# A change to a kernel

A Trainium2 kernel in Tile for eight cores. Each change is traced through the code before it is run; then its result is given, and at the end why.

## The inputs

From the reference program:

~~~python
kernel_name = 'mk_flamingo_gated_d1_seqx_r8_bae4a1'
~~~

The reference program's inputs, by name, type and shape, before any split over the cores:

~~~text
x: bfloat16 [8, 128, 256]
ctx_2048: bfloat16 [8, 128, 256]
g_xattn: bfloat16 [1]
g_ffn: bfloat16 [1]
L0_xattn_ssm_kernel: bfloat16 [16, 256]
L0_xattn_D: bfloat16 [16]
L0_ffn_w_gate: bfloat16 [1024, 256]
L0_ffn_w_up: bfloat16 [1024, 256]
L0_ffn_w_down: bfloat16 [256, 1024]
~~~

## The kernel

This version passes the check below.

~~~python
import concourse.bass as bass
from concourse import mybir
from concourse.libnrt import PhysicalAddress, get_dma_mask_from_physical
from concourse.masks import make_identity
from concourse.replica_groups import logical_to_physical_core_id
BF = mybir.dt.bfloat16
F16 = mybir.dt.float16
F32 = mybir.dt.float32
U16 = mybir.dt.uint16
ALU = mybir.AluOpType
ACT = mybir.ActivationFunctionType
AX = mybir.AxisListType
WOFF = 130.0
AOFF = 1536.0
EPS = 1e-5
def input_shard_spec():
    ax = ("core_a", "core_b", "hbm")
    return {
        "x": (None, ax, None),
        "ctx_2048": (None, ax, None),
        "L0_xattn_ssm_kernel": (ax, None),
        "L0_xattn_D": (ax,),
    }
def kernel(tc, ins, outs):
    with tc.sbuf_pool(name="sb", bufs=1) as sb, \
            tc.psum_pool(name="psA", bufs=4) as psA, \
            tc.psum_pool(name="psT", bufs=2) as psT, \
            tc.psum_pool(name="psB", bufs=1) as psB:
        with tc.manual_schedule():
            y, every, col, cc = body(tc, ins, sb, psA, psT, psB)
        finish(tc, outs[0], y, every, col, cc)
def body(tc, ins, sb, psA, psT, psB):
    nc = tc.nc
    V, S, G, T = nc.vector, nc.scalar, nc.gpsimd, nc.tensor
    def st(shape, dt, name):
        return sb.tile(shape, dt, name=name)
    kp = st([1, 384], BF, "kp")
    xr = st([128, 256], BF, "xr")
    kr = st([128, 256], BF, "kr")
    gg = st([128, 4], BF, "gg")
    M = st([128, 2, 256], BF, "M")
    wT = [st([128, 2, 1024], BF, "wgT"), st([128, 2, 1024], BF, "wuT"), st([128, 8, 256], BF, "wdT")]
    wnames = ["L0_ffn_w_gate", "L0_ffn_w_up", "L0_ffn_w_down"]
    ident = st([128, 128], BF, "ident")
    wsrc = st([128, 256], BF, "wsrc")
    cst = st([128, 7], F32, "cst")
    wu_ = st([128, 1], F32, "wu_")
    mask = st([128, 128], BF, "mask")
    kern = ins["L0_xattn_ssm_kernel"]
    kern0 = kern[:, :]
    kap = kp[:, :]
    nc.sync.dma_start(out=xr[:], in_=ins["x"][:, :, :].rearrange("b m l -> m b l"))
    G.dma_start(out=kr[:], in_=ins["ctx_2048"][:, :, :].rearrange("b m l -> m b l"))
    V.memset(cst[:, 0:1], -0.5)
    V.memset(kp[:, 0:128], 0.0)
    V.memset(wsrc[:], 0.0)
    V.memset(mask[:], 1.0)
    S.activation(wu_[:], cst[:, 0:1], ACT.Sigmoid)
    S.dma_start(out=kp[0:1, 128:384], in_=kern[0:1, :])
    nc.sync.dma_start(out=gg[:, 2:4], in_=ins["L0_xattn_D"][:].partition_broadcast(128))
    mr = st([128, 256], BF, "mr")
    G.dma_start(out=mr[:], in_=bass.AP(kern0.tensor, kern0.offset + 129, [[1, 128], [1, 256]]))
    make_identity(nc, ident[:])
    G.affine_select(out=mask[:], in_=mask[:], compare_op=ALU.is_ge, fill=0.0, base=0,
                    pattern=[[1, 128]], channel_multiplier=-1)
    G.dma_start(out=gg[:, 0:1], in_=ins["g_xattn"][:].partition_broadcast(128))
    def load_w(k, hf):
        n = 128 if k == 2 else 512
        nc.sync.dma_start_transpose(out=wT[k][:, :, hf * n:(hf + 1) * n],
                                    in_=ins[wnames[k]][hf * n:(hf + 1) * n, :])
    load_w(0, 0)
    identh = st([128, 128], F16, "identh")
    ones = st([128, 128], F32, "ones")
    negc = st([128, 1], BF, "negc")
    tg = st([128, 2], F32, "tg")
    C = st([128, 2, 257], BF, "C")
    Dd = st([128, 128], BF, "Dd")
    xch = st([128, 128], BF, "xch")
    V.memset(cst[:, 1:2], -WOFF)
    V.memset(cst[:, 2:3], -AOFF)
    V.memset(cst[:, 3:4], AOFF)
    V.memset(cst[:, 4:5], WOFF)
    V.memset(cst[:, 5:6], -1.0)
    V.memset(cst[:, 6:7], EPS / 2)
    V.memset(negc[:], -WOFF)
    V.memset(ones[:], 1.0 / 262144.0)
    V.memset(C[:], -1.0 / 256.0)
    V.memset(C[:, :, 256:257], 1.0 / 256.0)
    misc = psB.tile([128, 16], F32, name="misc")
    def warm(n, cols=128):
        wrm = psA.tile([128, 512], F32, name="Y", tag="Y")
        for _ in range(n):
            T.matmul(wrm[:, 0:cols], lhsT=wsrc[:, 0:128], rhs=wsrc[:, 0:cols], start=True, stop=True)
    warm(8, 256)
    s6 = st([128, V.BN_STATS_DIM], F32, "s6")
    mv1 = st([128, V.BN_AGGR_DIM], F32, "mv1")
    rs1 = st([128, 1], F32, "rs1")
    rt1 = st([128, 1], F32, "rt1")
    kT = st([128, 2, 128], BF, "kT")
    xTr = st([128, 2, 128], BF, "xTr")
    qT = st([128, 2, 128], BF, "qT")
    qn = st([128, 256], BF, "qn")
    kv = st([128, 2, 2, 8, 8, 8], BF, "kv")
    def c_diag(lb):
        V.tensor_tensor(out=C[:, lb, lb * 128:(lb + 1) * 128], in0=C[:, lb, lb * 128:(lb + 1) * 128], in1=ident[:], op=ALU.add)
    V.tensor_copy(identh[:], ident[:])
    V.bn_stats(s6[:], xr[:])
    c_diag(0)
    V.bn_aggr(mv1[:], s6[:])
    c_diag(1)
    V.tensor_tensor(out=kp[0:1, 128:129], in0=kp[0:1, 128:129], in1=gg[0:1, 2:3], op=ALU.add)
    load_w(0, 1)
    for k in range(1, 3):
        for hf in range(2):
            load_w(k, hf)
    V.tensor_scalar(out=rt1[:], in0=mv1[:, 1:2], scalar1=EPS, scalar2=None, op0=ALU.add)
    G.tensor_tensor(out=rs1[:], in0=rt1[:], in1=cst[:, 0:1], op=ALU.pow)
    kTp = psT.tile([128, 2, 128], BF, name="tp", tag="tp")
    for s in range(2):
        T.transpose(kTp[:, s, :], kr[:, s * 128:(s + 1) * 128], ident[:])
    xTp = psT.tile([128, 2, 128], BF, name="tp", tag="tp")
    for s in range(2):
        T.transpose(xTp[:, s, :], xr[:, s * 128:(s + 1) * 128], ident[:])
    warm(2)
    S.copy(xch[:], ident[:, ::-1])
    dsc = st([128, 1], F32, "dsc")
    S.copy(dsc[:], gg[:, 3:4])
    S.activation(Dd[:], ident[:], ACT.Copy, scale=dsc[:])
    nc.scalar.dma_start(out=M[:, 0, :], in_=bass.AP(kap.tensor, kap.offset + 128, [list(kap.ap[0]), [-1, 128], [1, 256]]))
    Mp = psA.tile([128, 512], F32, name="Y", tag="Y")
    T.matmul(Mp[:, 0:256], lhsT=xch[:], rhs=mr[:], start=True, stop=False)
    V.tensor_copy(kT[:], kTp[:])
    T.matmul(Mp[:, 0:128], lhsT=ident[:], rhs=Dd[:], start=False, stop=True)
    warm(4)
    def mk_kv(E, s, h):
        a = kT[:, s, h * 64:(h + 1) * 64].rearrange("p (i b) -> p i b", i=8)
        E.tensor_tensor(
            out=kv[:, s, h], in0=a.unsqueeze(2).to_broadcast([128, 8, 8, 8]),
            in1=a.unsqueeze(1).to_broadcast([128, 8, 8, 8]), op=ALU.mult)
    x1 = psB.tile([128, 257], F32, name="x1")
    mk_kv(V, 0, 1)
    mk_kv(G, 0, 0)
    mk_kv(G, 1, 0)
    G.dma_start(out=gg[:, 1:2], in_=ins["g_ffn"][:].partition_broadcast(128))
    V.tensor_scalar(out=qn[:], in0=xr[:], scalar1=mv1[:, 0:1], scalar2=rs1[:], op0=ALU.subtract, op1=ALU.mult)
    V.tensor_tensor(out=M[:, 1, 0:128], in0=Mp[:, 0:128], in1=mask[:], op=ALU.mult)
    S.activation(tg[:, 0:1], gg[:, 0:1], ACT.Tanh)
    S.copy(M[:, 1, 128:256], Mp[:, 128:256])
    mk_kv(V, 1, 1)
    every = st([128, 8, 256], BF, "every")
    P = st([128, 2, 8, 2, 64], BF, "P")
    Y = {}
    def y_new(lb, h):
        Y[lb, h] = psA.tile([128, 8, 8, 8], F32, name="Y", tag="Y")
    def y_off(h, start):
        T.matmul(Y[1, h][:], lhsT=M[:, h, 128:256], rhs=kv[:, 0, h], start=start, stop=False)
    def y_m(lb, h, start=False):
        T.matmul(Y[lb, h][:], lhsT=M[:, h, 0:128], rhs=kv[:, lb, h], start=start, stop=True)
    y_new(0, 1)
    qTp = psT.tile([128, 2, 128], BF, name="tp", tag="tp")
    for s in range(2):
        T.transpose(qTp[:, s, :], qn[:, s * 128:(s + 1) * 128], ident[:])
    y_m(0, 1, True)
    y_new(1, 1)
    y_off(1, True)
    y_m(1, 1)
    y_new(0, 0)
    y_m(0, 0, True)
    y_new(1, 0)
    y_off(0, True)
    part = st([128, 6], F32, "part")
    junk = st([128, 2048], BF, "junk")
    junk2 = st([128, 256], BF, "junk2")
    wq = [st([128, 2, 1024], BF, "wgq"), st([128, 2, 1024], BF, "wuq"), st([128, 8, 256], BF, "wdq")]
    ws = [st([128, 1], F32, f"ws{k}") for k in range(3)]
    wi = [st([128, 1], F32, f"wi{k}") for k in range(3)]
    wv = [st([128, 2048], BF, f"wv{k}") for k in range(3)]
    wflat = [wT[k][:].rearrange("p a b -> p (a b)") for k in range(3)]
    qflat = [wq[k][:].rearrange("p a b -> p (a b)") for k in range(3)]
    def absum(k, hf):
        n = wT[k].shape[2] // 2
        a = wT[k][:, :, hf * n:(hf + 1) * n]
        o = junk[:, hf * 1024:(hf + 1) * 1024].rearrange("p (a b) -> p a b", a=a.shape[1])
        S.activation(o, a, ACT.Abs, accum_out=part[:, 2 * k + hf:2 * k + hf + 1])
    def tot_mm(k):
        T.matmul(misc[:, 2 * k:2 * k + 2], lhsT=ones[:], rhs=part[:, 2 * k:2 * k + 2], start=True, stop=True)
    def tot_scale(k):
        V.tensor_scalar(out=ws[k][:], in0=misc[:, 2 * k:2 * k + 1], scalar1=misc[:, 2 * k + 1:2 * k + 2], scalar2=EPS,
                        op0=ALU.add, op1=ALU.add)
    def tot_recip(k):
        V.reciprocal(wi[k][:], ws[k][:])
    def round_(k, E=None, lo=0, hi=2048):
        (E or V).tensor_scalar(out=wv[k][:, lo:hi], in0=wflat[k][:, lo:hi], scalar1=wi[k][:], scalar2=WOFF, op0=ALU.mult, op1=ALU.add)
    def clip_(k, E=None, c=None, n=None, w=None):
        o, i = wq[k][:], wv[k][:].rearrange("p (a b) -> p a b", a=2)
        if n is not None:
            o, i = o[:, :, n * 512:(n + 1) * 512], i[:, :, n * 512:(n + 1) * 512]
        if c is not None:
            o, i = o[:, c, :], i[:, c, :]
        if w is not None:
            o, i = o[:, w[0]:w[1]], i[:, w[0]:w[1]]
        (E or V).tensor_scalar(out=o, in0=i, scalar1=WOFF - 1, scalar2=WOFF + 1, op0=ALU.max, op1=ALU.min)
    def qmult(lb, h, i0=0, i1=8, src=None):
        q = qT[:, lb, h * 64:(h + 1) * 64].rearrange("p (i b) -> p i b", i=8)[:, i0:i1]
        V.tensor_tensor(out=P[:, lb, i0:i1, h, :].rearrange("p i (j b) -> p i j b", j=8),
                        in0=(src if src is not None else Y[lb, h])[:, i0:i1],
                        in1=q.unsqueeze(2).to_broadcast([128, i1 - i0, 8, 8]), op=ALU.mult)
    def x1_mm(lb, i0=0, i1=8, last=False):
        for i in range(i0, i1):
            T.matmul(x1[:], lhsT=P[:, lb, i].rearrange("p h x -> p (h x)"), rhs=C[:, lb, :],
                     start=False, stop=(last and i == i1 - 1))
    def x1_x():
        for s in range(2):
            T.matmul(x1[:], lhsT=xTr[:, s, :], rhs=C[:, s, :], start=(s == 0), stop=False)
    absum(0, 0)
    V.tensor_scalar(out=qT[:], in0=qTp[:], scalar1=tg[:, 0:1], scalar2=None, op0=ALU.mult)
    V.tensor_copy(xTr[:], xTp[:])
    x1_x()
    qmult(0, 1)
    qmult(1, 1, 0, 4)
    qmult(0, 0, 0, 4)
    y_m(1, 0)
    absum(0, 1)
    x1_mm(0, 0, 2)
    tot_mm(0)
    x1_mm(0, 2, 4)
    qmult(0, 0, 4, 8)
    x1_mm(0, 4, 7)
    qmult(1, 0, 0, 4)
    x1_mm(0, 7, 8)
    x1_mm(1, 0, 4)
    qmult(1, 1, 4, 8)
    tot_scale(0)
    qmult(1, 0, 4, 8)
    tot_recip(0)
    round_(0, G, 0, 1024)
    round_(0, V, 1024, 2048)
    x1_mm(1, 4, 8, last=True)
    absum(1, 0)
    absum(1, 1)
    rs2 = st([128, 1], F32, "rs2")
    ssq = st([128, 1], F32, "ssq")
    mean = st([128, 1], F32, "mean")
    x1s = st([128, 256], F32, "x1s")
    am = st([128, 1], F32, "am")
    am2 = st([128, 1], F32, "am2")
    a2 = st([128, 1], F32, "a2")
    xq = st([128, 256], F16, "xq")
    xT = st([128, 2, 128], BF, "xT")
    clip_(0, c=1, w=(0, 128))
    V.tensor_reduce(out=am[:], in_=x1[:, 0:256], axis=AX.X, op=ALU.max, apply_absolute_value=True)
    S.activation(tg[:, 1:2], gg[:, 1:2], ACT.Tanh)
    S.activation(junk2[:], x1[:, 0:256], ACT.Square, accum_out=ssq[:])
    warm(8)
    tot_mm(1)
    warm(12)
    clip_(0, c=1, w=(128, 384))
    V.tensor_scalar(out=am2[:], in0=am[:], scalar1=EPS ** 1.5, scalar2=1.0 / 127.0, op0=ALU.max, op1=ALU.mult)
    clip_(0, c=1, w=(384, 640))
    V.reciprocal(a2[:], am2[:])
    tot_scale(1)
    absum(2, 0)
    absum(2, 1)
    xqp = []
    for s in range(2):
        V.tensor_scalar(out=xq[:, s * 128:(s + 1) * 128], in0=x1[:, s * 128:(s + 1) * 128], scalar1=a2[:],
                        scalar2=AOFF, op0=ALU.mult, op1=ALU.add)
        xqp.append(psT.tile([128, 128], F16, name="tp", tag="tp"))
        T.transpose(xqp[s][:], xq[:, s * 128:(s + 1) * 128], identh[:])
    tot_recip(1)
    clip_(0, c=0, w=(0, 512))
    V.tensor_scalar(out=xT[:, 0, :], in0=xqp[0][:], scalar1=AOFF, scalar2=None, op0=ALU.subtract)
    clip_(0, c=1, w=(640, 768))
    V.tensor_scalar(out=xT[:, 1, :], in0=xqp[1][:], scalar1=AOFF, scalar2=None, op0=ALU.subtract)
    G.tensor_scalar(out=rs2[:], in0=ssq[:], scalar1=1.0 / 256.0, scalar2=EPS, op0=ALU.mult, op1=ALU.add)
    G.tensor_tensor(out=rs2[:], in0=rs2[:], in1=cst[:, 0:1], op=ALU.pow)
    fg = st([128, 1], F32, "fg")
    fu = st([128, 1], F32, "fu")
    fi = st([128, 1], F32, "fi")
    cu = st([128, 1], F32, "cu")
    bg = st([128, 1], F32, "bg")
    G.tensor_scalar(out=fg[:], in0=am2[:], scalar1=rs2[:], scalar2=ws[0][:], op0=ALU.mult, op1=ALU.mult)
    G.tensor_scalar(out=fu[:], in0=am2[:], scalar1=rs2[:], scalar2=ws[1][:], op0=ALU.mult, op1=ALU.mult)
    ng = psT.tile([128, 1], F32, name="tp", tag="tp")
    def round1(E, n):
        E.tensor_scalar(out=wv[1][:].rearrange("p (a b) -> p a b", a=2)[:, :, n * 512:(n + 1) * 512],
                        in0=wT[1][:, :, n * 512:(n + 1) * 512], scalar1=wi[1][:], scalar2=WOFF, op0=ALU.mult, op1=ALU.add)
    def clip1(lo, hi):
        V.tensor_scalar(out=wq[1][:, :, lo:hi], in0=wv[1][:].rearrange("p (a b) -> p a b", a=2)[:, :, lo:hi],
                        scalar1=WOFF - 1, scalar2=WOFF + 1, op0=ALU.max, op1=ALU.min)
    round1(G, 1)
    round1(V, 0)
    h = st([128, 1024], F16, "h")
    ha = st([128, 1024], F16, "ha")
    sig = st([128, 2, 512], F32, "sig")
    gps, ups = [], []
    hs = st([128, 1], F32, "hs")
    ah = st([128, 1], F32, "ah")
    fl = st([128, 1], F32, "fl")
    def ffn_mm(k, lo, hi, lst, mid=None, cs=(0, 1)):
        p = (psA if hi < 1024 or k == 0 else psT).tile([128, 512], F32, name="Y", tag="Y" if hi < 1024 or k == 0 else "tp")
        for j, c in enumerate(cs):
            T.matmul(p[:, 0:hi - lo], lhsT=xT[:, c, :], rhs=wq[k][:, c, lo:hi], start=(j == 0), stop=(j == 1))
            if mid and j == 0:
                mid()
        lst.append((p, lo, hi))
    def ng_mm():
        for c in range(2):
            T.matmul(ng[:], lhsT=xT[:, c, :], rhs=negc[:], start=(c == 0), stop=(c == 1))
    def gate(n):
        S.activation(sig[:, n, :], gps[n][0][:], ACT.Sigmoid, bias=bg[:], scale=fg[:])
    ffn_mm(0, 0, 512, gps, mid=ng_mm)
    V.tensor_scalar(out=bg[:], in0=ng[:], scalar1=fg[:], scalar2=None, op0=ALU.mult)
    gate(0)
    clip_(0, c=1, w=(768, 1024))
    clip_(0, c=0, w=(512, 1024))
    ffn_mm(0, 512, 1024, gps, cs=(1, 0))
    clip1(0, 256)
    clip1(256, 512)
    V.tensor_copy(cu[:], ng[:])
    V.reciprocal(fi[:], fu[:])
    clip1(512, 1024)
    gate(1)
    ffn_mm(1, 0, 256, ups)
    ffn_mm(1, 256, 512, ups)
    ffn_mm(1, 512, 1024, ups)
    tot_mm(2)
    G.tensor_scalar(out=fl[:], in0=fi[:], scalar1=EPS, scalar2=1.0 / 127.0, op0=ALU.mult, op1=ALU.mult)
    S.activation(junk2[:, 0:2], misc[:, 4:6], ACT.Identity, bias=cst[:, 6:7], accum_out=ws[2][:])
    G.tensor_tensor(out=wi[2][:], in0=ws[2][:], in1=cst[:, 5:6], op=ALU.pow)
    sflat = sig[:].rearrange("p a b -> p (a b)")
    for p, lo, hi in ups:
        V.scalar_tensor_tensor(out=h[:, lo:hi], in0=p[:, 0:hi - lo], scalar=cu[:], in1=sflat[:, lo:hi],
                               op0=ALU.add, op1=ALU.mult)
    S.activation(ha[:, 0:512], h[:, 0:512], ACT.Abs)
    S.copy(mean[:], x1[:, 256:257])
    S.activation(x1s[:], x1[:, 0:256], ACT.Identity, bias=mean[:])
    for q in (0, 1, 3):
        round_(2, G, q * 512, q * 512 + 512)
    for n in (1,):
        V.tensor_scalar(out=ha[:, n * 512:(n + 1) * 512].bitcast(U16), in0=h[:, n * 512:(n + 1) * 512].bitcast(U16),
                        scalar1=0x7FFF, scalar2=None, op0=ALU.bitwise_and)
    round_(2, V, 1024, 1536)
    V.tensor_scalar(out=ha[:], in0=ha[:], scalar1=1.0 / 127.0, scalar2=fl[:], op0=ALU.mult, op1=ALU.max, accum_out=hs[:])
    V.reciprocal(ah[:], hs[:])
    for q in (2, 0, 1, 3):
        S.activation(qflat[2][:, q * 512:q * 512 + 512], wv[2][:, q * 512:q * 512 + 512], ACT.Sign, bias=cst[:, 1:2])
    col = tc.collective(replica_groups=[list(range(8))], shared_outs=[every[:]], sems=1)
    cc = col.__enter__()
    c1 = st([128, 1], F32, "c1")
    c2 = st([128, 1], F32, "c2")
    c3 = st([128, 1], F32, "c3")
    G.tensor_tensor(out=c1[:], in0=fu[:], in1=ws[2][:], op=ALU.mult)
    G.tensor_tensor(out=c2[:], in0=c1[:], in1=tg[:, 1:2], op=ALU.mult)
    G.tensor_tensor(out=c3[:], in0=c2[:], in1=hs[:], op=ALU.mult)
    hq = st([128, 8, 128], F16, "hq")
    hT = st([128, 8, 128], BF, "hT")
    dn = psB.tile([128, 257], F32, name="x1")[:, 0:256]
    for lo, hi in ((4, 6), (0, 2), (2, 4), (6, 8)):
        V.tensor_scalar(out=hq[:, lo:hi, :].rearrange("p a b -> p (a b)"), in0=h[:, lo * 128:hi * 128], scalar1=ah[:],
                        scalar2=AOFF, op0=ALU.mult, op1=ALU.add)
    warm(30)
    order = (4, 5, 0, 1, 2, 3, 6, 7)
    for lo in order[::2]:
        hp = psA.tile([128, 2, 128], F16, name="Y", tag="Y")
        for k in range(2):
            T.transpose(hp[:, k, :], hq[:, lo + k, :], identh[:])
        V.tensor_scalar(out=hT[:, lo:lo + 2, :], in0=hp[:], scalar1=AOFF, scalar2=None, op0=ALU.subtract)
    for c in order:
        T.matmul(dn, lhsT=hT[:, c, :], rhs=wq[2][:, c, :], start=(c == 4), stop=(c == 7))
    y = st([128, 256], BF, "y")[:]
    V.scalar_tensor_tensor(out=y, in0=dn, scalar=c3[:], in1=x1s[:], op0=ALU.mult, op1=ALU.add)
    return y, every, col, cc
def finish(tc, out, y, every, col, cc):
    nc = tc.nc
    ov = out[:, :, :].rearrange("b (r m) l -> m b r l", r=8)
    (recv,) = cc.sems
    for arm in tc.SwitchCoreId([mybir.EngineType.Pool, mybir.EngineType.SP], n=128):
        me = arm.logical % 8
        cores = [PhysicalAddress.from_phys(logical_to_physical_core_id(arm.logical - me + r, 0), node_id=0)
                 for r in range(8)]
        masks = [get_dma_mask_from_physical(p.phys, cores[0].phys) for p in cores]
        cc.remote_dma(every[:, me, :], y, remote_sem=recv, pid=cores[0].pnc, routing_id=cores[0].rid,
                      dma_engine_mask=masks[me])
        if me == 0:
            cc.wait_inc(recv, sum(bin(m).count("1") for m in masks), acquire=[every[:]])
            nc.sync.dma_start(out=ov, in_=every[:])
    col.__exit__(None, None, None)
~~~

## The check

Each version is built for the chip and then run in the instruction-level simulator with its race detector on. The run must end, and the outputs must be finite and agree with the reference within bounds. A version can fail by a data race, a semaphore race, a deadlock, NaN or inf, wrong values, a read of memory that it has not written, or a refusal by the build. The simulator fills memory that was never written with NaN and refuses most reads of bytes that still belong to an earlier tile. Tile gives a tile its slot at its first write; tiles of one tag take their slots in the order in which the code first writes them, while other ready work may be reordered; a deadlock over slots is found when the kernel is built. The race detector takes semaphore waits and drains, with what follows from them, as order. Queue order serves between TensorE's matmuls and transposes, except in the row-tile case below; on another engine it does not order a compute instruction's write after an earlier compute instruction's read, whatever the distance. It also counts as data races, when nothing orders them, two engines on one PSUM bank and 32-partition quadrant, reads included; two matmuls from different row tiles of one tiling mode into one bank and quadrant; and two Pool instructions in which different Q7 cores both read or both write the same 16 partitions, the cores being counted from each operand's start partition. A wait on an engine's compute instruction covers its earlier compute instructions. Most reads of SBUF or PSUM bytes last written under another tensor's name are refused, padding included.

## Change 1, to the kernel above

~~~diff
--- before.py
+++ after.py
@@ -95,9 +95,10 @@
     s6 = st([128, V.BN_STATS_DIM], F32, "s6")
     mv1 = st([128, V.BN_AGGR_DIM], F32, "mv1")
     rs1 = st([128, 1], F32, "rs1")
-    rt1 = st([128, 1], F32, "rt1")
+    nm = st([128, 1], F32, "nm")
+    xc = st([128, 257], BF, "xc")
+    V.memset(xc[:, 256:257], 0.0)
     kT = st([128, 2, 128], BF, "kT")
-    xTr = st([128, 2, 128], BF, "xTr")
     qT = st([128, 2, 128], BF, "qT")
     qn = st([128, 256], BF, "qn")
     kv = st([128, 2, 2, 8, 8, 8], BF, "kv")
@@ -113,19 +114,17 @@
     for k in range(1, 3):
         for hf in range(2):
             load_w(k, hf)
-    V.tensor_scalar(out=rt1[:], in0=mv1[:, 1:2], scalar1=EPS, scalar2=None, op0=ALU.add)
-    G.tensor_tensor(out=rs1[:], in0=rt1[:], in1=cst[:, 0:1], op=ALU.pow)
+    V.tensor_scalar(out=nm[:], in0=mv1[:, 0:1], scalar1=-1.0, scalar2=None, op0=ALU.mult)
+    G.tensor_scalar(out=rs1[:], in0=mv1[:, 1:2], scalar1=EPS, scalar2=-0.5, op0=ALU.add, op1=ALU.pow)
     kTp = psT.tile([128, 2, 128], BF, name="tp", tag="tp")
     for s in range(2):
         T.transpose(kTp[:, s, :], kr[:, s * 128:(s + 1) * 128], ident[:])
-    xTp = psT.tile([128, 2, 128], BF, name="tp", tag="tp")
-    for s in range(2):
-        T.transpose(xTp[:, s, :], xr[:, s * 128:(s + 1) * 128], ident[:])
-    warm(2)
+    warm(4)
     S.copy(xch[:], ident[:, ::-1])
     dsc = st([128, 1], F32, "dsc")
     S.copy(dsc[:], gg[:, 3:4])
     S.activation(Dd[:], ident[:], ACT.Copy, scale=dsc[:])
+    S.activation(xc[:, 0:256], xr[:], ACT.Identity, bias=nm[:])
     nc.scalar.dma_start(out=M[:, 0, :], in_=bass.AP(kap.tensor, kap.offset + 128, [list(kap.ap[0]), [-1, 128], [1, 256]]))
     Mp = psA.tile([128, 512], F32, name="Y", tag="Y")
     T.matmul(Mp[:, 0:256], lhsT=xch[:], rhs=mr[:], start=True, stop=False)
@@ -210,11 +209,9 @@
             T.matmul(x1[:], lhsT=P[:, lb, i].rearrange("p h x -> p (h x)"), rhs=C[:, lb, :],
                      start=False, stop=(last and i == i1 - 1))
     def x1_x():
-        for s in range(2):
-            T.matmul(x1[:], lhsT=xTr[:, s, :], rhs=C[:, s, :], start=(s == 0), stop=False)
+        T.matmul(x1[:], lhsT=ident[:], rhs=xc[:], start=True, stop=False)
     absum(0, 0)
     V.tensor_scalar(out=qT[:], in0=qTp[:], scalar1=tg[:, 0:1], scalar2=None, op0=ALU.mult)
-    V.tensor_copy(xTr[:], xTp[:])
     x1_x()
     qmult(0, 1)
     qmult(1, 1, 0, 4)
@@ -235,6 +232,7 @@
     tot_recip(0)
     round_(0, G, 0, 1024)
     round_(0, V, 1024, 2048)
+    clip_(0, G, c=0, w=(512, 1024))
     x1_mm(1, 4, 8, last=True)
     absum(1, 0)
     absum(1, 1)
@@ -250,7 +248,7 @@
     clip_(0, c=1, w=(0, 128))
     V.tensor_reduce(out=am[:], in_=x1[:, 0:256], axis=AX.X, op=ALU.max, apply_absolute_value=True)
     S.activation(tg[:, 1:2], gg[:, 1:2], ACT.Tanh)
-    S.activation(junk2[:], x1[:, 0:256], ACT.Square, accum_out=ssq[:])
+    S.activation(junk2[:], x1[:, 0:256], ACT.Square, scale=1.0 / 16.0, accum_out=ssq[:])
     warm(8)
     tot_mm(1)
     warm(12)
@@ -272,15 +270,15 @@
     V.tensor_scalar(out=xT[:, 0, :], in0=xqp[0][:], scalar1=AOFF, scalar2=None, op0=ALU.subtract)
     clip_(0, c=1, w=(640, 768))
     V.tensor_scalar(out=xT[:, 1, :], in0=xqp[1][:], scalar1=AOFF, scalar2=None, op0=ALU.subtract)
-    G.tensor_scalar(out=rs2[:], in0=ssq[:], scalar1=1.0 / 256.0, scalar2=EPS, op0=ALU.mult, op1=ALU.add)
-    G.tensor_tensor(out=rs2[:], in0=rs2[:], in1=cst[:, 0:1], op=ALU.pow)
+    G.tensor_scalar(out=rs2[:], in0=ssq[:], scalar1=EPS, scalar2=-0.5, op0=ALU.add, op1=ALU.pow)
     fg = st([128, 1], F32, "fg")
     fu = st([128, 1], F32, "fu")
     fi = st([128, 1], F32, "fi")
     cu = st([128, 1], F32, "cu")
     bg = st([128, 1], F32, "bg")
-    G.tensor_scalar(out=fg[:], in0=am2[:], scalar1=rs2[:], scalar2=ws[0][:], op0=ALU.mult, op1=ALU.mult)
-    G.tensor_scalar(out=fu[:], in0=am2[:], scalar1=rs2[:], scalar2=ws[1][:], op0=ALU.mult, op1=ALU.mult)
+    sx = st([128, 1], F32, "sx")
+    G.tensor_tensor(out=sx[:], in0=am2[:], in1=rs2[:], op=ALU.mult)
+    G.tensor_tensor(out=fg[:], in0=sx[:], in1=ws[0][:], op=ALU.mult)
     ng = psT.tile([128, 1], F32, name="tp", tag="tp")
     def round1(E, n):
         E.tensor_scalar(out=wv[1][:].rearrange("p (a b) -> p a b", a=2)[:, :, n * 512:(n + 1) * 512],
@@ -289,7 +287,9 @@
         V.tensor_scalar(out=wq[1][:, :, lo:hi], in0=wv[1][:].rearrange("p (a b) -> p a b", a=2)[:, :, lo:hi],
                         scalar1=WOFF - 1, scalar2=WOFF + 1, op0=ALU.max, op1=ALU.min)
     round1(G, 1)
+    clip_(0, c=1, w=(768, 1024))
     round1(V, 0)
+    G.tensor_tensor(out=fu[:], in0=sx[:], in1=ws[1][:], op=ALU.mult)
     h = st([128, 1024], F16, "h")
     ha = st([128, 1024], F16, "ha")
     sig = st([128, 2, 512], F32, "sig")
@@ -312,8 +312,6 @@
     ffn_mm(0, 0, 512, gps, mid=ng_mm)
     V.tensor_scalar(out=bg[:], in0=ng[:], scalar1=fg[:], scalar2=None, op0=ALU.mult)
     gate(0)
-    clip_(0, c=1, w=(768, 1024))
-    clip_(0, c=0, w=(512, 1024))
     ffn_mm(0, 512, 1024, gps, cs=(1, 0))
     clip1(0, 256)
     clip1(256, 512)
@@ -333,7 +331,7 @@
         V.scalar_tensor_tensor(out=h[:, lo:hi], in0=p[:, 0:hi - lo], scalar=cu[:], in1=sflat[:, lo:hi],
                                op0=ALU.add, op1=ALU.mult)
     S.activation(ha[:, 0:512], h[:, 0:512], ACT.Abs)
-    S.copy(mean[:], x1[:, 256:257])
+    S.activation(mean[:], x1[:, 256:257], ACT.Identity, bias=mv1[:, 0:1])
     S.activation(x1s[:], x1[:, 0:256], ACT.Identity, bias=mean[:])
     for q in (0, 1, 3):
         round_(2, G, q * 512, q * 512 + 512)
~~~

### Trace

1. The hunks, in diff order.
- Setup: `rt1` and `xTr` go. `nm` ([128,1] F32) and `xc` ([128,257] BF) come, with a V memset of `xc[:, 256:257]`.
- Statistics: V writes `nm = -mean`. G computes `rs1` in one `tensor_scalar` (add, pow).
- `xTp` (tag `tp`) and its transposes go; `warm(2)` becomes `warm(4)`; S writes `xc[:, 0:256]`.
- `x1_x` becomes one matmul of `ident` by `xc`; the copy into `xTr` goes.
- G gains `clip_(0, G, c=0, w=(512, 1024))`.
- `Square` takes scale 1/16, and `rs2` becomes one G instruction.
- `fg` and `fu` are formed through `sx`, and `fu` moves after `round1`.
- `clip_(0, c=1, w=(768, 1024))` moves earlier; V's c=0 512:1024 clip goes.
- `mean` takes `mv1[:, 0:1]` as bias.

2. `xc`: who writes it before `x1_x`? V writes column 256 with 0.0, and S writes 0:256 with `xr + nm`. Together they cover all 257 columns that `rhs=xc[:]` reads. `nm` comes from `mv1[:, 0:1]`, after `bn_aggr`. Writers and reader are on three engines, and the kernel has no hand-written waits in this part, so the tile dependencies supply the order. The instructions stand in producer-before-consumer order. Both operands are BF in SBUF and the output is 257 fp32 = 1028 bytes, inside one 2 KiB bank.

3. Is `x1` the same quantity? Before, `lhsT=xTr[:, s, :]` against `C[:, s, :]` contracted over l. C has 1 - 1/256 on the diagonal, -1/256 elsewhere and 1/256 in column 256. The result was x minus its mean in 0:256, and the mean in 256. Now identity times `xc` gives x minus mean in 0:256 and 0 in 256. The `P` terms still go through C, so their centring and mean remain. Column 256 now lacks the mean of x. `S.activation(mean[:], x1[:, 256:257], ACT.Identity, bias=mv1[:, 0:1])` adds it back, with `mv1` per row m, the same partition. The sum agrees.

4. Precision: 255/256 is exact in bf16, so the old x terms were products of bf16 values summed in fp32. `xc` now rounds the centred value to bf16, a relative error of up to 2^-8. The result `y` is itself BF, so this is of the size of the final rounding. A few of the 127-level quantised values may move by one step. Nothing here grows into a gross error.

5. Accumulation flags: `start=True` on the single matmul covers all 257 columns and all 128 partitions. The Trainium skill (PSUM page) says the first matmul must clear the bits for its bank and quadrants. Later `x1_mm` calls use `start=False` and accumulate onto these columns. `tot_mm(0)` writes `misc`, a separate PSUM tile, between them, so it does not clear x1's bits.

6. Slot rotation of `tp`, bufs=2. New order of first writes: kTp, qTp, xqp[0], xqp[1], ng, the third `ups` tile. qTp takes the second slot without any wait. xqp[0] needs kTp freed by `V.tensor_copy(kT[:], kTp[:])`, long before. xqp[1] needs qTp freed by the `qT` write, also before. ng needs xqp[0] freed by the `xT[:, 0, :]` write on V, which precedes ng's first matmul. The third `ups` needs xqp[1] freed by `xT[:, 1, :]`. No holder waits on a later tile. `Y` keeps its count, since `warm(4)` takes one tile as `warm(2)` did.

7. Could S's new `xc` activation stall in a circle? It waits on V's `nm`, which follows the `kp` addition that waits on the `gg[:, 2:4]` DMA and the `kp` DMA. The `kp` DMA is issued on S's queue earlier than the activation. The M load, after `xc` on S, needs that same `kp` addition anyway. There is no cycle.

8. Coverage of `wq[0]`. c=1: 0:128, 128:384, 384:640, 640:768, 768:1024. c=0: 0:512 by V, 512:1024 by G. The G clip reads flat 512:1024 of `wv[0]`, which G's own `round_(0, G, 0, 1024)` writes just before. Both start at partition 0, so each Q7 core reads its own 16 partitions. The remaining dependency is one of tracked tiles. The first gate matmul reads 0:512 of both halves, and the second reads 512:1024; every clip stands before its reader. The G clip and V's c=0 clip touch disjoint columns, and GpSimd touches only SBUF.

9. Scaling: the sum of (x/16)^2 is the sum of squares over 256, so `(ssq + EPS)^-0.5` equals the old `rs2`. The accumulator feeds only `rs2`. `sx = am2*rs2`, `fg = sx*ws0`, `fu = sx*ws1`: the same products. `ws[1]` is written by `tot_scale(1)` earlier. Readers of `fu` (`V.reciprocal(fi[:], fu[:])` and `c1`) come later in the text; readers of `fg` (`bg`, `gate`) also.

10. Operand legality: does G accept `op1=ALU.pow` with immediate -0.5 in `tensor_scalar`? The kernel already runs pow on G through `tensor_tensor`, and two-op `tensor_scalar` on G with immediates. The combination is new, and the Trainium skill does not list ALU ops per instruction form. An immediate is fp32, the input is fp32, and variance plus EPS is positive, so no NaN follows. This stays a residual build question rather than a shown fault.

11. PSUM engines: the S reads of x1 (`Square`, `mean`, `x1s`) and V's `tensor_reduce` keep their places. The changes add no PSUM reader; removing `xTp` takes one away. Space is nearly level: `xc` replaces `xTr` with 514 bytes against 512, plus a few [128,1] tiles.

12. Weighing: centring, mean restoration, slot rotation, clip coverage and scaling all close. The riskiest new access is the G clip that reads G's freshly rounded `wv[0]` and feeds the second gate matmul; it closes by same-core partitions and tracked tiles, its columns exactly those V dropped. The pow form on G is the only open point. The forecast is a pass.

Verdict before the run: it passes the check (chance of passing: 84 in 100).

### Result

The version was refused by the build.

~~~text
AssertionError: tensor_scalar on nc.gpsimd: op0=add and op1=pow must each be one of bypass, add, subtract, mult, max, min, is_equal, is_gt, is_ge, is_le, is_lt, the Pool engine's TENSOR_SCALAR op set (neuron-cc: NCC_IXCG966 "Instruction engine check failed (Pool)"; a bit-vector op pair is a Vector-engine-only form there, NCC_IBIR766). not_equal and the bit-vector ops run on nc.vector.tensor_scalar; divide, pow, mod and abs_max on neither engine's tensor_scalar
~~~

## Why change 1 failed

Another version passed the same check. Against the failing version:

~~~diff
--- before.py
+++ after.py
@@ -95,6 +95,7 @@
     s6 = st([128, V.BN_STATS_DIM], F32, "s6")
     mv1 = st([128, V.BN_AGGR_DIM], F32, "mv1")
     rs1 = st([128, 1], F32, "rs1")
+    rt1 = st([128, 1], F32, "rt1")
     nm = st([128, 1], F32, "nm")
     xc = st([128, 257], BF, "xc")
     V.memset(xc[:, 256:257], 0.0)
@@ -109,13 +110,14 @@
     c_diag(0)
     V.bn_aggr(mv1[:], s6[:])
     c_diag(1)
+    V.tensor_scalar(out=rt1[:], in0=mv1[:, 1:2], scalar1=EPS, scalar2=None, op0=ALU.add)
+    V.tensor_scalar(out=nm[:], in0=mv1[:, 0:1], scalar1=-1.0, scalar2=None, op0=ALU.mult)
     V.tensor_tensor(out=kp[0:1, 128:129], in0=kp[0:1, 128:129], in1=gg[0:1, 2:3], op=ALU.add)
     load_w(0, 1)
     for k in range(1, 3):
         for hf in range(2):
             load_w(k, hf)
-    V.tensor_scalar(out=nm[:], in0=mv1[:, 0:1], scalar1=-1.0, scalar2=None, op0=ALU.mult)
-    G.tensor_scalar(out=rs1[:], in0=mv1[:, 1:2], scalar1=EPS, scalar2=-0.5, op0=ALU.add, op1=ALU.pow)
+    G.tensor_tensor(out=rs1[:], in0=rt1[:], in1=cst[:, 0:1], op=ALU.pow)
     kTp = psT.tile([128, 2, 128], BF, name="tp", tag="tp")
     for s in range(2):
         T.transpose(kTp[:, s, :], kr[:, s * 128:(s + 1) * 128], ident[:])
@@ -230,8 +232,8 @@
     tot_scale(0)
     qmult(1, 0, 4, 8)
     tot_recip(0)
-    round_(0, G, 0, 1024)
-    round_(0, V, 1024, 2048)
+    round_(0, G, 0, 768)
+    round_(0, V, 768, 2048)
     clip_(0, G, c=0, w=(512, 1024))
     x1_mm(1, 4, 8, last=True)
     absum(1, 0)
@@ -248,7 +250,7 @@
     clip_(0, c=1, w=(0, 128))
     V.tensor_reduce(out=am[:], in_=x1[:, 0:256], axis=AX.X, op=ALU.max, apply_absolute_value=True)
     S.activation(tg[:, 1:2], gg[:, 1:2], ACT.Tanh)
-    S.activation(junk2[:], x1[:, 0:256], ACT.Square, scale=1.0 / 16.0, accum_out=ssq[:])
+    S.activation(junk2[:], x1[:, 0:256], ACT.Square, accum_out=ssq[:])
     warm(8)
     tot_mm(1)
     warm(12)
@@ -270,7 +272,8 @@
     V.tensor_scalar(out=xT[:, 0, :], in0=xqp[0][:], scalar1=AOFF, scalar2=None, op0=ALU.subtract)
     clip_(0, c=1, w=(640, 768))
     V.tensor_scalar(out=xT[:, 1, :], in0=xqp[1][:], scalar1=AOFF, scalar2=None, op0=ALU.subtract)
-    G.tensor_scalar(out=rs2[:], in0=ssq[:], scalar1=EPS, scalar2=-0.5, op0=ALU.add, op1=ALU.pow)
+    G.tensor_scalar(out=rs2[:], in0=ssq[:], scalar1=1.0 / 256.0, scalar2=EPS, op0=ALU.mult, op1=ALU.add)
+    G.tensor_tensor(out=rs2[:], in0=rs2[:], in1=cst[:, 0:1], op=ALU.pow)
     fg = st([128, 1], F32, "fg")
     fu = st([128, 1], F32, "fu")
     fi = st([128, 1], F32, "fi")
~~~

The change folds add-then-power into a single Pool instruction. In the setup part it writes `G.tensor_scalar(out=rs1[:], in0=mv1[:, 1:2], scalar1=EPS, scalar2=-0.5, op0=ALU.add, op1=ALU.pow)`. Later it writes the same pair of ops for `rs2` from `ssq`. The message gives the deciding rule: both ops of a Pool `tensor_scalar` must come from a short list (bypass, add, subtract, mult, max, min and five comparisons). It names `op0=add and op1=pow`, and adds that pow runs on neither engine's `tensor_scalar`. The `rs1` line comes first in the code, so it is likely the one that raised the assertion; the message prints no operands, and the `rs2` line breaks the same rule.

The repair removes both. For `rs1` it restores `rt1` with a Vector add and `G.tensor_tensor(out=rs1[:], in0=rt1[:], in1=cst[:, 0:1], op=ALU.pow)`, where `cst[:, 0:1]` holds -0.5. For `rs2` it uses a mult/add `tensor_scalar` followed by a `tensor_tensor` pow. This is a cure: the same arithmetic is written in instruction forms that the build accepts. The other differing lines, the place of the `nm` instruction and the rounding split at 768 instead of 1024, use no pow and do not bear on the refusal. Dropping the 1/16 scale in `Square` goes with it, since the 1/256 factor returns to the Pool instruction.

On a chip. The build refuses this version, so no program exists and nothing reaches a chip.

The trace in hindsight. Step 10 asked the right question, "does G accept `op1=ALU.pow` with immediate -0.5 in `tensor_scalar`?", and left it as "a residual build question". It leaned on pow in `tensor_tensor` and on two-op `tensor_scalar` as if legality of each part carried over to the pair. Step 9 checked the `rs2` arithmetic without asking about the op. The printed evidence was the passing kernel's shape: the `rs1` and `rs2` power steps were split, with a memset -0.5 column in `cst` as a tensor operand, the power for `wi[2]` was a `tensor_tensor` too, and every Pool `tensor_scalar` there used only mult and add. That pattern hinted at a restriction, though the rule itself is stated only by the message; a reader who knew the Pool op set could have settled it.

Step 12 ranked the G clip as the riskiest access and forecast a pass, while the one point that it left open was the fault. Step 8 says the G clip reads `wv[0]` written by G's own rounding; that holds in the failing version, where G rounds 0:1024. Step 11's sum of 514 against 512 bytes stands.

To carry over. When a change fuses a `tensor_tensor` power on Pool into a `tensor_scalar`, check both ops against the op set of that instruction form on that engine; pow being accepted in `tensor_tensor` does not make it legal in `tensor_scalar`.
